# A change to a kernel

A Trainium2 kernel in raw Bass. Each change is traced through the code before it is run; then its result is given, and at the end why.

## The inputs

The reference program's inputs, by name, type and shape:

~~~text
x: float32 [8, 128, 512]
ctx_1024: float32 [8, 2048, 512]
L0_xattn_wq: float32 [512, 512]
L0_xattn_bq: float32 [512]
L0_xattn_wk: float32 [512, 512]
L0_xattn_bk: float32 [512]
L0_xattn_wv: float32 [512, 512]
L0_xattn_bv: float32 [512]
L0_xattn_wo: float32 [512, 512]
L0_xattn_bo: float32 [512]
L0_attn_Wq: float32 [1024, 512]
L0_attn_Wk: float32 [1024, 512]
L0_attn_Wv: float32 [1024, 512]
L0_attn_Wo: float32 [512, 1024]
L0_attn_lq1: float32 [16, 32]
L0_attn_lk1: float32 [16, 32]
L0_attn_lq2: float32 [16, 32]
L0_attn_lk2: float32 [16, 32]
L0_attn_rms_scale: float32 [64]
L0_ffn_gate_w: float32 [512, 8]
L0_ffn_gate_b: float32 [8]
L0_ffn_expert_w: float32 [8, 512, 512]
L0_ffn_expert_b: float32 [8, 512]
~~~

## The kernel

This version passes the check below. Parts that the changes do not touch are left out, as marked.

~~~python
from contextlib import ExitStack
import numpy as np
import concourse.bass as bass
from concourse import mybir
F32 = mybir.dt.float32
F32R = mybir.dt.float32r
BF16 = mybir.dt.bfloat16
ALU = mybir.AluOpType
ACT = mybir.ActivationFunctionType
AX = mybir.AxisListType
RMAX = bass.bass_isa.ReduceOp.max
P = 128
B = 8
D = 512
KD = D // P
KV = 2048
NB = KV // P
HD = 32
G = D // P
HG = P // HD
# ... lines 21 to 23 left out
HEADS = 16
# ... lines 25 to 30 left out
def product(nc, out, lhs, rhs, first, last):
    nc.tensor.matmul(out, lhs[0], rhs[0], start=first, stop=False)
    nc.tensor.matmul(out, lhs[0], rhs[1], start=False, stop=False)
    return nc.tensor.matmul(out, lhs[1], rhs[0], start=False, stop=last)
def f32(ap):
    return ap.bitcast(F32)
def reached(engine, sem, count):
    if not isinstance(count, int) or count > 0:
        engine.wait_ge(sem, count)
# ... lines 40 to 44 left out
class Shared:
    def __init__(self, nc, ctx):
        def sem(name):
            return ctx.enter_context(nc.semaphore(name))
        self.ident = ctx.enter_context(nc.sbuf_tensor("ident", [P, P], F32))
        self.o_st = ctx.enter_context(nc.sbuf_tensor("b_o", [P, 2, P], F32))
        base = nc.sbuf_base
        ctx.enter_context(nc.sbuf_tensor("arena", [P, 2 * KD * KV], F32))
        side = nc.sbuf_base
        ctx.enter_context(nc.sbuf_tensor("side", [P, KD * KV], F32))
# ... lines 55 to 61 left out
        self.x1 = at(0, "x1", B, D)
        self.o_sb = at(QUARTER, "o_sb", G, B, P)
# ... lines 64 to 66 left out
        self.oT = [at(QUARTER + (1 + i) * W2, f"e_oT{i}", KB, P, dt=F32R) for i in range(2)]
        self.zT = at(QUARTER + 3 * W2, "f_zT", TOK)
        self.bias = at(QUARTER, "f_eb", D)
# ... lines 70 to 74 left out
        self.wo_raw = at(KD * D, "wo_raw", KD, D, origin=side)
        self.woT = [at((2 + i) * KD * D, f"woT{i}", KD, D, dt=F32R, origin=side) for i in range(2)]
        self.o_half = [[at(KD * D + (2 * n + i) * D, f"o_half{n}{i}", G, P, dt=F32R, origin=side)
                        for i in range(2)] for n in range(2)]
# ... lines 79 to 82 left out
        self.split_done = sem("b_split_done")
        self.k_done = sem("b_k_done")
        self.v_done = sem("b_v_done")
        self.o_out = [sem(f"o_out{i}") for i in range(2)]
# ... lines 87 to 90 left out
        self.wo_hi = sem("wo_hi")
        self.wo_lo = sem("wo_lo")
        self.o_in = [sem(f"o_in{i}") for i in range(2)]
        self.bo_in = sem("bo_in")
        self.o_hi = sem("o_hi")
        self.o_lo = sem("o_lo")
        self.bo_done = sem("bo_done")
        self.y_moved = sem("y_moved")
        self.y_done = sem("y_done")
# ... lines 100 to 102 left out
class Norm:
    def __init__(self, nc, ctx, name, parts=((0, B),)):
        self.nc = nc
        self.parts = parts
        self.stats = ctx.enter_context(nc.sbuf_tensor(f"{name}_stats", [P, B, 6], F32))
        self.mv = ctx.enter_context(nc.sbuf_tensor(f"{name}_mv", [P, B, 2], F32))
        self.veps = ctx.enter_context(nc.sbuf_tensor(f"{name}_veps", [P, B], F32))
        self.root = ctx.enter_context(nc.sbuf_tensor(f"{name}_root", [P, B], F32))
        self.rstd = ctx.enter_context(nc.sbuf_tensor(f"{name}_rstd", [P, B], F32))
        self.tmp = ctx.enter_context(nc.sbuf_tensor(f"{name}_tmp", [P, B], F32))
        self.step = ctx.enter_context(nc.semaphore(f"{name}_step"))
        self.root_ready = ctx.enter_context(nc.semaphore(f"{name}_root_ready"))
# ... lines 115 to 118 left out
    def tile_stats(self, x, t):
        self.stats_of(x[:, t, :], t)
# ... lines 121 to 168 left out
def queries_and_first_chunk(nc, x, ctx_in, w, q_d, cin, kT, shared):
    with ExitStack() as ctx:
        def sb(name, shape, dt=F32):
            return ctx.enter_context(nc.sbuf_tensor(name, shape, dt))
        def sem(name):
            return ctx.enter_context(nc.semaphore(name))
        ident, w_sb, wkT, wvT, cT, v = shared.ident, shared.w_sb, shared.wkT, shared.wvT, shared.cT, shared.v
# ... lines 176 to 181 left out
        bank = [ctx.enter_context(nc.psum_tensor(f"a_ps{i}", [P, 512], F32)) for i in range(8)]
        norm = Norm(nc, ctx, "a_norm")
# ... lines 184 to 187 left out
        full = sem("a_full")
# ... lines 189 to 206 left out
        RING = len(bank)
# ... lines 208 to 242 left out
        def _(pe):
# ... lines 244 to 258 left out
            for u, (kind, i, j) in enumerate(order):
# ... lines 260 to 282 left out
                elif kind == "k":
                    if j == 0:
                        pe.wait_ge(w_lo, counted("w", 0, KD - 1))
                        pe.wait_ge(shared.split_done, counted("c", 0, 3))
# ... lines 287 to 302 left out
                last.then_inc(full, 1)
        @block.scalar
        def _(act):
            for u, (kind, i, j) in enumerate(order):
# ... lines 307 to 310 left out
                act.wait_ge(full, u + 1)
                out = bank[u % RING]
                if kind == "w":
                    nc.scalar.activation(weights[i][1][0][:, j, :], out[:, :], ACT.Copy).then_inc(w_hi, 1)
                elif kind == "c":
                    nc.scalar.activation(context_place(cT[0], i, j), two(out), ACT.Copy).then_inc(shared.hi_done, 1)
                elif kind == "x":
                    nc.scalar.activation(xT[0][:, j, i * 512:(i + 1) * 512], out[:, :], ACT.Copy).then_inc(x_hi, 1)
                elif kind == "k":
                    at = key_place(0, j, 0)
                    nc.scalar.activation(kT[:, at:at + 512], out[:, :], ACT.Identity,
                                         bias=bk[:, j:j + 1]).then_inc(shared.k_done, 1)
                elif kind == "v":
                    nc.scalar.activation(v[:, j * D:(j + 1) * D], out[:, :], ACT.Copy).then_inc(shared.v_done, 1)
                else:
# ... lines 326 to 328 left out
                    nc.scalar.activation(q_st[:, n % 4, :], out[:, :], ACT.Identity,
                                         bias=bq[:, j:j + 1]).then_inc(q_done, 1)
        @block.vector
        def _(dve):
# ... lines 333 to 336 left out
            def applied(half):
                for t in range(4 * half, 4 * half + 4):
                    norm.apply(xs[t], xs[t], t).then_inc(normed, 1)
            for u, (kind, i, j) in enumerate(order):
# ... lines 341 to 352 left out
                out = bank[u % RING]
# ... lines 354 to 357 left out
                elif kind == "c":
                    hi, lo = [context_place(a, i, j) for a in cT]
                    dve.wait_ge(shared.hi_done, count)
                    nc.vector.tensor_tensor(lo, two(out), f32(hi), ALU.subtract).then_inc(shared.split_done, 1)
                elif kind == "x":
# ... lines 363 to 374 stand in the diff
        def sem(name):
            return ctx.enter_context(nc.semaphore(name))
        SLOTS = B * G
        SLOT = 8
        CHUNK = 4
        BUFS = 7
        FIRST, LAST = SLOT, (SLOTS + 4) * SLOT + 3
        ADDS = 2 * CHUNK - 1
        MAXIMA = CHUNK * CHUNK
        TAIL = SLOTS - 4
# ... lines 385 to 398 left out
        def turned_slot(beat):
            return steps(beat, 27, SLOT, SLOTS)
        def spread_slot(beat):
            return steps(beat, 28, SLOT, SLOTS)
        def exp_step(beat):
            return steps(beat, 30, 2, SLOTS * CHUNK)
        def value_steps(beat):
            n = steps(beat, 34, 4, SLOTS * CHUNK // 2)
            return () if n is None else (2 * n, 2 * n + 1)
        def sum_slot(beat):
            return steps(beat, 40, SLOT, SLOTS)
# ... lines 410 to 419 stand in the diff
        RING, BANK, LAST_IN = {}, {}, {}
        def enter(unit, beat):
            banks = BANKS if beat < SLOTS * SLOT else BANKS - 1
            RING[unit] = len(RING)
            BANK[unit] = RING[unit] % banks
            LAST_IN[unit] = after[BANK[unit]]
            after[BANK[unit]] = unit
        after = [None] * BANKS
        for beat in range(FIRST, LAST):
            if (x0 := projected(beat)) is not None:
# ... lines 430 to 443 left out
        ident, cT, v = shared.ident, shared.cT, shared.v
        wkT, wvT = shared.wkT, shared.wvT
        ones = sb("b_ones", [P, HD])
# ... lines 447 to 451 left out
        top = sb("b_top", [P, 2, HG])
        spread = sb("b_spread", [P, HG, P])
        mb = sb("b_mb", [P, HG * P])
        acc = sb("b_acc", [P, 2, HG * P])
# ... lines 456 to 458 left out
        o_sb, x1, woT, wo_raw = shared.o_sb, shared.x1, shared.woT, shared.wo_raw
        bo = nc.alloc_sbuf_tensor_at("b_bo", [P, D], F32, offset=cin_at + 4 * 3 * D)
        o_half = [[nc.alloc_sbuf_tensor_at(f"b_o_half{n}{i}", [P, G, P], F32R, offset=cin_at + 4 * (2 * n + i) * D)[:, :, :]
                   for i in range(2)] for n in range(2)] + shared.o_half
        work = [ctx.enter_context(nc.psum_tensor(f"b_work{i}", [P, 512], F32)) for i in range(BANKS)]
# ... lines 464 to 469 stand in the diff
        work_full = sem("b_work_full")
        hi_done, split_done, k_done, v_done = shared.hi_done, shared.split_done, shared.k_done, shared.v_done
        mx_done = sem("b_mx_done")
        s_moved = sem("b_s_moved")
        top_done = sem("b_top_done")
        spread_done = sem("b_spread_done")
# ... lines 476 to 485 left out
        o_out = shared.o_out
        block = ctx.enter_context(nc.Block())
        @block.sync
        def _(sp):
# ... lines 490 to 494 left out
            def load_queries(n):
                b, g = divmod(n, G)
                sp.dma_start(q[:, n % 3, :], q_d[g, b]).then_inc(q_in[n % 3], 16)
# ... lines 498 to 501 left out
            for beat in range(FIRST, LAST):
# ... lines 503 to 511 left out
                if n is not None and n < SLOTS - 1:
                    b, g = divmod(n, G)
                    sp.wait_ge(o_done, n + 1)
                    sp.dma_start(o_d[g, b, :, :], o_st[:, n % 2, :]).then_inc(o_out[n % 2], 16)
                if beat == LATE - 7:
                    sp.wait_ge(work_full, RING["V", SLOTS - 2, CHUNK - 1] + 1)
                    sp.dma_start(x1[:, 0:4, :], x[0:4].rearrange("b p d -> p b d")).then_inc(shared.x_in[0], 16)
                    sp.wait_ge(split_done, SLOTS * CHUNK)
                    sp.dma_start(bo[:, :], w["bo"].rearrange("(a d) -> a d", a=1).broadcast_to([P, D])
                                 ).then_inc(shared.bo_in, 16)
                if beat == LATE - 3:
                    sp.wait_ge(work_full, RING["K", SLOTS - 1, G - 1] + 1)
                    sp.dma_start(shared.wo, w["wo"].rearrange("(o p) d -> p o d", p=P)).then_inc(shared.wo_in, 16)
                if beat == LATE + 2:
# ... lines 526 to 535 stand in the diff
                    for g in range(G - 1):
                        sp.dma_start(shared.o_sb[:, g, B - 1, :], o_d[g, B - 1]).then_inc(shared.o_in[1], 16)
        @block.gpsimd
        def _(pool):
            nc.gpsimd.memset(ones[:, :], 1.0).then_inc(const, 1)
            def context_lo(p, k):
# ... lines 542 to 547 stand in the diff
                nc.gpsimd.tensor_tensor(x1[:, t, :], x1[:, t, :], bo[:, :], ALU.add).then_inc(shared.bo_done, 1)
            def weight_lo(k):
                pool.wait_ge(shared.wo_hi, k + 1)
                nc.gpsimd.tensor_tensor(woT[1][:, k, :], wo_raw[:, k, :], f32(woT[0][:, k, :]),
                                        ALU.subtract).then_inc(shared.wo_lo, 1)
            def output_lo(t):
                pool.wait_ge(shared.o_hi, t + 1)
                hi, lo = o_half[t % 4]
                nc.gpsimd.tensor_tensor(lo, o_sb[:, :, t, :], f32(hi), ALU.subtract).then_inc(shared.o_lo, 1)
            def sums(n):
                m, c = divmod(n, CHUNK)
                buf = n % BUFS
                pool.wait_ge(exp_done, n + 1)
                if c == 0:
                    if m:
                        pool.wait_ge(od_full, m)
                    nc.gpsimd.tensor_tensor(acc[:, :, :], s[:, buf, 0:2, :], s[:, buf, 2:4, :],
                                            ALU.add).then_inc(sum_done, 1)
                else:
                    for i in range(2):
                        pool.wait_ge(sum_done, m * ADDS + 2 * c - 1 + i)
                        nc.gpsimd.tensor_tensor(acc[:, :, :], acc[:, :, :], s[:, buf, 2 * i:2 * i + 2, :],
                                                ALU.add).then_inc(sum_done, 1)
            for beat in range(FIRST, LAST):
                if (x0 := transposed(beat)) is not None:
                    context_lo(*x0)
                if (n := exp_step(beat)) is not None and n < TAIL * CHUNK:
                    sums(n)
                if beat < LATE:
# ... lines 577 to 593 stand in the diff
        @block.tensor
        def _(pe):
            pe.wait_ge(const, 1)
            def wait_evicted(unit):
                if unit is not None:
                    kind, m, n = unit
                    if kind == "K":
                        pe.wait_ge(k_done, m * CHUNK + n + 1)
                    elif kind == "V":
                        pe.wait_ge(v_done, m * CHUNK + n + 1)
                    elif kind == "M":
# ... lines 605 to 612 stand in the diff
                wait_evicted(LAST_IN[unit])
                return work[BANK[unit]]
            def keys(p, g):
                bank = bank_of(("K", p, g))
                if g == 0:
                    pe.wait_ge(split_done, (p + 1) * CHUNK)
                for k in range(KD):
                    last = product(nc, bank[:, :], [a[:, k, g * P:(g + 1) * P] for a in wkT],
                                   [a[:, p % 2, k, :] for a in cT], k == 0, k == KD - 1)
                last.then_inc(work_full, 1)
            def values(p, i):
# ... lines 624 to 627 left out
                last.then_inc(work_full, 1)
# ... lines 629 to 678 left out
            def turn(kind, m, src, ready, count):
# ... lines 680 to 683 left out
                last.then_inc(work_full, 1)
            def turn_weight(k):
# ... lines 686 to 689 left out
                last.then_inc(work_full, 1)
            def project_tile(t):
                bank = bank_of(("Y", t, 0))
                pe.wait_ge(shared.wo_lo, KD)
# ... lines 694 to 697 left out
                last.then_inc(work_full, 1)
# ... lines 699 to 720 left out
        def _(act):
            act.wait_ge(bias_in, 32)
            for beat in range(FIRST, LAST):
                if beat > FIRST and (x0 := projected(beat - 1)) is not None:
                    p, u = x0
                    b, c = divmod(p, CHUNK)
                    if u < CHUNK:
                        i, bank = RING["K", p, u], work[BANK["K", p, u]]
                        act.wait_ge(work_full, i + 1)
# ... lines 730 to 732 left out
                        nc.scalar.activation(kT[:, at:at + 512], bank[:, :], ACT.Identity,
                                             bias=bk[:, u:u + 1]).then_inc(k_done, 1)
                    else:
                        u -= CHUNK
                        i, bank = RING["V", p, u], work[BANK["V", p, u]]
                        act.wait_ge(work_full, i + 1)
# ... lines 739 to 742 left out
                        if step == P:
                            nc.scalar.activation(v[:, at[0]:at[0] + D], bank[:, :],
                                                 ACT.Copy).then_inc(v_done, 1)
                        else:
# ... lines 747 to 751 left out
                                out = rows[:, :, at[0]:at[0] + P]
                            nc.scalar.activation(out, bank[:, :].rearrange("p (g r) -> p g r", g=G),
                                                 ACT.Copy).then_inc(v_done, 1)
                if (m := spread_slot(beat - 1)) is not None:
                    i, bank = RING["B", m, 0], work[BANK["B", m, 0]]
# ... lines 757 to 781 stand in the diff
                    nc.scalar.activation(cT[0][:, p % 2, k, :], cin[:, 1, k % 2, :], ACT.Copy).then_inc(hi_done, 1)
                if (m := spread_slot(beat)) is not None:
                    act.wait_ge(top_done, m + 1)
                    nc.scalar.activation(spread[:, :, :], top[:, m % 2, :].rearrange("p (j o) -> p j o", o=1)
                                         .broadcast_to([P, HG, P]), ACT.Copy).then_inc(spread_done, 1)
                if (n := exp_step(beat)) is not None:
                    act.wait_ge(sub_done, n + 1)
                    part = s[:, n % BUFS, :, :].rearrange("p t n -> p (t n)")
                    nc.scalar.activation(part, part, ACT.Exp, scale=SCALE).then_inc(exp_done, 1)
                if (m := normal_slot(beat)) is not None:
                    g = m % G
                    act.wait_ge(od_free, m + 1)
                    if m >= 2:
                        act.wait_ge(o_out[m % 2], 16 * (m // 2))
                    nc.scalar.activation(o_st[:, m % 2, :], oq[:, :], ACT.Identity,
                                         bias=bv[:, g:g + 1]).then_inc(o_done, 1)
                if (n := move_step(beat)) is not None:
                    act.wait_ge(mx_done, CHUNK * (n + 1))
                    if n >= BUFS:
                        act.wait_ge(pv_done, n - BUFS + 1)
                        if (n - BUFS) // CHUNK < TAIL:
                            act.wait_ge(sum_done, sums_of(n - BUFS))
# ... lines 804 to 811 stand in the diff
                reached(dve, split_done, u - 2 + 2 * CHUNK + 1 if u >= 2 else 0)
                nc.vector.transpose(cin[:, 1, k % 2, :], cin[:, 0, k % 2, :]).then_inc(turned, 1)
# ... lines 814 to 819 stand in the diff
                    if c == 0:
                        dve.wait_ge(mb_done, m + 1)
                    nc.vector.tensor_tensor(
# ... lines 823 to 837 stand in the diff
                        dve.wait_ge(od_full, m + 1)
                    else:
                        dve.wait_ge(pv_done, (m + 1) * CHUNK)
                    sums = psO[:, P:2 * P] if m < TAIL else work[BANKS - 1][:, 0:P]
                    nc.vector.reciprocal(rD[:, :], sums).then_inc(rd_done, 1)
                    dve.wait_ge(rd_done, m + 1)
                    reached(dve, o_done, m)
                    nc.vector.tensor_tensor(oq[:, :], psO[:, 0:P], rD[:, :], ALU.mult).then_inc(od_free, 1)
                if (x0 := turned_next(beat)) is not None:
                    context_turned(*x0)
                if (n := score_step(beat)) is not None:
# ... lines 849 to 856 left out
def transpose_units(nc, pe, bank, ident, src, blocks, u, full, lo_done):
    for k in range(src.shape[2] // P):
        for o4 in range(blocks // 4):
            if u >= len(bank):
                pe.wait_ge(lo_done, u - len(bank) + 1)
            for o in range(4):
                last = nc.tensor.transpose(bank[u % len(bank)][:, o * P:(o + 1) * P],
                                           src[:, 4 * o4 + o, k * P:(k + 1) * P], ident)
# ... lines 865 to 870 stand in the diff
            return ctx.enter_context(nc.sbuf_tensor(name, shape, dt))
        self.coef = sb("e_coef", [P, HEADS, 2])
        self.rs = sb("e_rs", [P, 1])
        self.expo = sb("e_expo", [P, HEADS])
        self.three = sb("e_three", [P, HEADS])
# ... lines 876 to 882 stand in the diff
        def sem(name):
            return ctx.enter_context(nc.semaphore(name))
        ident, o_sb, woT, x1, x1T = shared.ident, shared.o_sb, shared.woT, shared.x1, shared.x1T
# ... lines 886 to 903 stand in the diff
        full = sem("c_full")
        hi_done = sem("c_hi")
# ... lines 906 to 930 stand in the diff
                                    base=0, pattern=[[-1, P]], channel_multiplier=1).then_inc(made, 1)
            nc.gpsimd.memset(consts.expo[:, :], -0.5)
# ... lines 933 to 941 stand in the diff
                pe.wait_ge(normed, 4 * half + 4)
                u = transpose_units(nc, pe, bank, ident[:, :], xn[:, 4 * half:4 * half + 4, :], 4, u, full, lo_done)
            pe.wait_ge(lam_step, 5)
            nc.tensor.matmul(psL[:, 0:HEADS], ones[:, :], lam_diag[:, :], start=True, stop=True).then_inc(lam_full, 1)
        def places():
            for half in range(2):
                for k in range(KD):
                    yield U_X + 4 * half + k, [a[:, k, half * 512:(half + 1) * 512] for a in x1T]
        @block.scalar
        def _(act):
            for n, (u, (hi, _)) in enumerate(places()):
                if u == U_X:
# ... lines 954 to 961 stand in the diff
                if u == U_X + 1:
                    norm.scalar(act, 1)
        @block.vector
        def _(dve):
            at = list(places())
            def lo(n):
                u, (hi, low) = at[n]
                dve.wait_ge(hi_done, n + 1)
                nc.vector.tensor_tensor(low, bank[u % 4][:, :], f32(hi), ALU.subtract).then_inc(lo_done, 1)
            dve.wait_ge(o_hi, 1)
            nc.vector.tensor_tensor(oT[1][:, 0:G - 1, :], o_sb[:, 0:G - 1, LAST, :], f32(oT[0][:, 0:G - 1, :]),
                                    ALU.subtract).then_inc(o_lo, 1)
# ... lines 974 to 1005 stand in the diff
                                    ALU.mult).then_inc(lam_step, 1)
            for n in range(2 * KD):
                lo(n)
# ... lines 1009 to 1014 stand in the diff
            nc.vector.tensor_copy(consts.ident_b[:, :], ident[:, :])
            nc.vector.tensor_copy(consts.mask_b[:, :, :], mask[:, :].rearrange("p (o n) -> p o n", o=1)
                                  .broadcast_to([P, HG, P]))
class SelfBuffers:
    def __init__(self, nc, ctx, wn_at, shared):
        base = nc.sbuf_base
        ctx.enter_context(nc.sbuf_tensor("wT", [P, 4 * KD * W2], F32))
        def at(start, name, *shape, dt=F32, origin=base):
            return nc.alloc_sbuf_tensor_at(name, [P, *shape], dt, offset=origin + 4 * start)[(slice(None),) * (len(shape) + 1)]
        SIZE = KD * W2
        self.wT = [[at((2 * r + i) * SIZE, f"d_wT{r}{i}", KD, W2, dt=F32R) for i in range(2)] for r in range(2)]
        self.woT = [at((2 + i) * SIZE, f"e_woT{i}", KB, D, dt=F32R) for i in range(2)]
        self.k2 = at(0, "k2_sb", 2, KB // 2, P, origin=wn_at)
        self.sm = at(KB * P, "e_sm", 2, 2, 2, KB // 2, P, origin=wn_at)
        self.q2 = shared.q2
        self.o_sb = at(5 * W2, "e_o", W2, origin=wn_at)
        self.sq = at(6 * W2, "e_sq", W2, origin=wn_at)
        self.on = at(7 * W2, "e_on", W2, origin=wn_at)
        self.oT = shared.oT
        self.xn = at(KB * P, "f_xn", B, D, origin=wn_at)
        self.ws = [at(i * SIZE, f"f_ws{i}", 2, KD, D, dt=F32R) for i in range(2)]
def load_self(sp, q2_d, k2_d, bufs, consts, b, hf):
    sp.dma_start(bufs.q2[:, hf, :, :], q2_d[b, hf, :, :, :]).then_inc(consts.qk_in[hf], 16)
    sp.dma_start(bufs.k2[:, hf, :, :], k2_d[b, hf, :, :, :]).then_inc(consts.qk_in[hf], 16)
def self_projections(nc, w, q2_d, k2_d, v2, wn, bufs, consts, shared):
    with ExitStack() as ctx:
        def sb(name, shape, dt=F32):
            return ctx.enter_context(nc.sbuf_tensor(name, shape, dt))
        def sem(name):
            return ctx.enter_context(nc.semaphore(name))
        ident, x1T = shared.ident, shared.x1T
        wT, woT = bufs.wT, bufs.woT
        st = sb("d_st", [P, 4, 512])
        bank = [ctx.enter_context(nc.psum_tensor(f"d_ps{i}", [P, 512], F32)) for i in range(8)]
        w_in = shared.wqk_in
        full = sem("d_full")
# ... lines 1051 to 1060 left out
        def _(sp):
# ... lines 1062 to 1065 left out
            sp.wait_ge(full, U_KT)
# ... lines 1067 to 1076 left out
            sp.wait_ge(full, U_V)
# ... lines 1078 to 1080 left out
        def _(pe):
# ... lines 1082 to 1084 left out
            def heads(r, u, first):
                pe.wait_ge(done, first)
                for blk in range(KB):
                    for half in range(2):
# ... lines 1089 to 1092 left out
                        last.then_inc(full, 1)
# ... lines 1094 to 1150 left out
def differential_attention_and_experts(nc, w_next, out_d, q2_d, k2_d, v2, bufs, consts, shared, norm):
    with ExitStack() as ctx:
        def sb(name, shape, dt=F32):
            return ctx.enter_context(nc.sbuf_tensor(name, shape, dt))
        def sem(name):
            return ctx.enter_context(nc.semaphore(name))
        N = KB // 2
        ident, x1 = shared.ident, shared.x1
        coef, rs, expo, three = consts.coef, consts.rs, consts.expo, consts.three
        mask_b, ident_b, qk_in = consts.mask_b, consts.ident_b, consts.qk_in
        k2, q2, woT, sm, o_sb, sq, on, oT = (bufs.k2, bufs.q2, bufs.woT, bufs.sm, bufs.o_sb, bufs.sq,
# ... lines 1162 to 1171 left out
        root = sb("e_root", [P, HEADS])
# ... lines 1173 to 1199 left out
        zT, bias, gate, gateT = shared.zT, shared.bias, shared.gate, shared.gateT
# ... lines 1201 to 1483 left out
        def _(act):
            def batch(b, front, back, out, end):
                if not front and not back and out:
                    norm.scalar(act, 0)
                for hf in range(2):
# ... lines 1489 to 1493 left out
                    def exponentials(i):
                        for j in (2 * i, 2 * i + 1):
# ... lines 1496 to 1498 left out
                            for u in range(N):
                                last = nc.scalar.activation(sm[:, hf, i, j % 2, u, :], psS[:, j, u, :], ACT.Exp,
                                                            bias=low[:, hf, j, u:u + 1], scale=-1.0,
# ... lines 1502 to 1561 left out
        def _(dve):
# ... lines 1563 to 1634 left out
            def inputs_normed(t0, t1):
                for t in range(t0, t1):
                    norm.apply(x1[:, t, :], xn[:, t, :], t).then_inc(normed_in, 1)
# ... lines 1638 to 1647 left out
            nc.vector.tensor_tensor(z[:, :, :], psW[:, 0:B * NE].rearrange("p (t e) -> p t e", t=B),
                                    gb[:, :].rearrange("p (o e) -> p o e", o=1).broadcast_to([P, B, NE]),
                                    ALU.add).then_inc(z_step, 1)
            dve.wait_ge(z_step, 1)
            nc.vector.tensor_reduce(r1[:, :], z[:, :, :], AX.X, ALU.max).then_inc(z_step, 1)
# ... lines 1653 to 1655 left out
            nc.vector.tensor_reduce(r1[:, :], z[:, :, :], AX.X, ALU.add).then_inc(z_step, 1)
# ... lines 1657 to 1659 left out
            nc.vector.tensor_tensor(z[:, :, :], z[:, :, :], over_experts(r2), ALU.mult).then_inc(z_step, 1)
            dve.wait_ge(z_step, 6)
            nc.vector.scalar_tensor_tensor(out=sel[:, :, :], in0=z[:, :, :], scalar=THRESHOLD, in1=z[:, :, :],
                                           op0=ALU.is_ge, op1=ALU.mult).then_inc(z_step, 1)
            dve.wait_ge(z_step, 7)
            nc.vector.tensor_reduce(r1[:, :], sel[:, :, :], AX.X, ALU.add).then_inc(z_step, 1)
# ... lines 1666 to 1668 left out
            nc.vector.tensor_tensor(r2[:, :], r2[:, :], r1[:, :], ALU.add).then_inc(z_step, 1)
# ... lines 1670 to 1672 left out
            nc.vector.tensor_tensor(gate[:, :, 0:NE], sel[:, :, :], over_experts(r1),
                                    ALU.mult).then_inc(z_step, 1)
            dve.wait_ge(z_step, Z_STEPS)
            for n, (kind, e, t) in enumerate(units):
# ... lines 1677 to 1682 left out
                if kind == "e":
                    nc.vector.scalar_tensor_tensor(out=x1[:, t, :], in0=bank, scalar=gate[:, t, e:e + 1],
                                                   in1=x1[:, t, :], op0=ALU.mult, op1=ALU.add).then_inc(unit_done, 1)
                else:
                    nc.vector.tensor_tensor(x1[:, t, :], bank, x1[:, t, :], ALU.add).then_inc(unit_done, 1)
def perceiver_layer(nc, x, ctx_in, wx, wa, wf, out):
    q_d = nc.dram_tensor("q_scratch", [G, B, P, P], F32).ap()
    o_d = nc.dram_tensor("o_scratch", [G, B, P, P], F32).ap()
    q2_d = nc.dram_tensor("q2_scratch", [B, 2, P, KB // 2, P], F32).ap()
    k2_d = nc.dram_tensor("k2_scratch", [B, 2, P, KB // 2, P], F32).ap()
# ... lines 1693 to 1711 stand in the diff
_XATTN = ("wq", "bq", "wk", "bk", "wv", "bv", "wo", "bo")
_ATTN = ("Wq", "Wk", "Wv", "Wo", "lq1", "lk1", "lq2", "lk2", "rms_scale")
_FFN = ("gate_w", "gate_b", "expert_w", "expert_b")
_INS = (["x", "ctx_1024"] + [f"L0_xattn_{n}" for n in _XATTN] + [f"L0_attn_{n}" for n in _ATTN]
        + [f"L0_ffn_{n}" for n in _FFN])
# ... lines 1717 to 1730 left out
~~~

## The check

Each version is built for the chip and then run in the instruction-level simulator with its race detector on. The run must end, and the outputs must be finite and agree with the reference within bounds. A version can fail by a data race, a semaphore race, a deadlock, NaN or inf, wrong values, a read of memory that it has not written, or a refusal by the build. The simulator fills memory that was never written with NaN and refuses most reads of bytes that still belong to an earlier tile. The race detector takes semaphore waits and drains, with what follows from them, as order. Queue order serves between TensorE's matmuls and transposes, except in the row-tile case below; on another engine it does not order a compute instruction's write after an earlier compute instruction's read, whatever the distance. It also counts as data races, when nothing orders them, two engines on one PSUM bank and 32-partition quadrant, reads included; two matmuls from different row tiles of one tiling mode into one bank and quadrant; and two Pool instructions in which different Q7 cores both read or both write the same 16 partitions, the cores being counted from each operand's start partition. A wait on an engine's compute instruction covers its earlier compute instructions. Most reads of SBUF or PSUM bytes last written under another tensor's name are refused, padding included.

## Change 1, to the kernel above

~~~diff
--- before.py
+++ after.py
@@ -363,12 +363,7 @@
                     hi, lo = [a[:, j, i * 512:(i + 1) * 512] for a in xT]
                     dve.wait_ge(x_hi, count)
                     nc.vector.tensor_tensor(lo, out[:, :], f32(hi), ALU.subtract).then_inc(x_lo, 1)
-def add_tile(nc, pool, shared, t):
-    pool.wait_ge(shared.bo_done, t + 1)
-    pool.wait_ge(shared.y_moved, t + 1)
-    nc.gpsimd.tensor_tensor(shared.x1[:, t, :].rearrange("p (g d) -> p g d", g=G), shared.o_sb[:, :, t, :],
-                            shared.x1[:, t, :].rearrange("p (g d) -> p g d", g=G), ALU.add).then_inc(shared.y_done, 1)
-def cross_attention(nc, x, ctx_in, w, q_d, o_d, cin, cin_at, kT, norm, shared):
+def cross_attention(nc, x, ctx_in, w, q_d, o_d, cin, cin_at, kT, norm, w_next, consts, shared):
     with ExitStack() as ctx:
         def sb(name, shape, dt=F32):
             return ctx.enter_context(nc.sbuf_tensor(name, shape, dt))
@@ -410,10 +405,10 @@
         def normal_slot(beat):
             return steps(beat, 40, SLOT, SLOTS)
         LATE = SLOTS * SLOT
-        W_BEAT = {0: LATE + 5, 1: LATE + 5, 2: LATE + 7, 3: LATE + 7}
-        O_BEAT = {0: LATE + 8, 1: LATE + 9, 2: LATE + 12, 3: LATE + 13, 4: LATE + 15, 5: LATE + 17, 6: LATE + 20}
-        Y_BEAT = {0: LATE + 12, 1: LATE + 16, 2: LATE + 19, 3: LATE + 20, 4: LATE + 21, 5: LATE + 23, 6: LATE + 25}
-        TILES = B - 1
+        W_BEAT = {0: LATE + 1, 1: LATE + 1, 2: LATE + 3, 3: LATE + 3}
+        O_BEAT = {0: LATE + 5, 1: LATE + 7, 2: LATE + 9, 3: LATE + 11, 4: LATE + 13, 5: LATE + 17, 6: LATE + 21}
+        Y_BEAT = {0: LATE + 8, 1: LATE + 12, 2: LATE + 16, 3: LATE + 18, 4: LATE + 20, 5: LATE + 23}
+        TILES, ADDED = B - 2, 4
         def late_units(table, beat):
             return [n for n, at in table.items() if at == beat]
         BANKS = 3
@@ -464,6 +459,7 @@
         psS = ctx.enter_context(nc.psum_tensor("b_psS", [P, HG, 512], F32))
         psO = ctx.enter_context(nc.psum_tensor("b_psO", [P, 512], F32))
         const = sem("b_const")
+        y_added = sem("b_y_added")
         turned = sem("b_turned")
         bias_in = sem("b_bias_in")
         q_in = [sem(f"b_q_in{i}") for i in range(3)]
@@ -526,10 +522,12 @@
                     sp.wait_ge(work_full, RING["V", SLOTS - 1, CHUNK - 1] + 1)
                     sp.dma_start(x1[:, 4:8, :], x[4:8].rearrange("b p d -> p b d")).then_inc(shared.x_in[1], 16)
                     for i in range(2):
-                        sp.wait_ge(o_out[i], 16 * G * TILES // 2)
+                        sp.wait_ge(o_out[i], 16 * G * (B - 1) // 2)
                     for g in range(G):
-                        sp.dma_start(o_sb[:, g, 0:TILES, :], o_d[g, 0:TILES].rearrange("b p t -> p b t")
+                        sp.dma_start(o_sb[:, g, 0:B - 1, :], o_d[g, 0:B - 1].rearrange("b p t -> p b t")
                                      ).then_inc(shared.o_in[0], 16)
+                    for i, name in enumerate(("lq1", "lq2", "lk1", "lk2")):
+                        sp.dma_start(consts.lam_in_sb[:, i, :], w_next[name]).then_inc(consts.lam_in, 16)
                 if n == SLOTS - 2:
                     for i in range(2):
                         sp.wait_ge(o_out[i], 16 * (SLOTS // 2 - i))
@@ -542,6 +540,10 @@
                 pool.wait_ge(hi_done, p * CHUNK + k + 1)
                 nc.gpsimd.tensor_tensor(cT[1][:, p % 2, k, :], cin[:, 1, k % 2, :], f32(cT[0][:, p % 2, k, :]),
                                         ALU.subtract).then_inc(split_done, 1)
+            def add(t):
+                pool.wait_ge(shared.y_moved, t + 1)
+                nc.gpsimd.tensor_tensor(x1[:, t, :].rearrange("p (g d) -> p g d", g=G), o_sb[:, :, t, :],
+                                        x1[:, t, :].rearrange("p (g d) -> p g d", g=G), ALU.add).then_inc(shared.y_done, 1)
             def bias(t):
                 pool.wait_ge(shared.bo_in, 16)
                 pool.wait_ge(shared.x_in[t // 4], 16)
@@ -577,17 +579,18 @@
                     continue
                 if (n := score_step(beat)) is not None:
                     pool.wait_ge(s_full, n + 1)
-                    for t in {LATE: (0, 1), LATE + 2: (2, 3), LATE + 4: (4, 5), LATE + 6: (6, 7)}.get(beat, ()):
-                        bias(t)
-                    for k in {LATE + 8: (0, 1), LATE + 10: (2, 3)}.get(beat, ()):
-                        weight_lo(k)
-                    for t in {LATE + 12: (0, 1), LATE + 14: (2, 3), LATE + 16: (4,), LATE + 18: (5,)}.get(beat, ()):
-                        output_lo(t)
-                if beat == LATE + 20:
+                    for work_of, n in {
+                            0: ((bias, 0), (bias, 1)), 2: ((weight_lo, 0), (weight_lo, 1)),
+                            4: ((weight_lo, 2), (weight_lo, 3)), 6: ((output_lo, 0), (bias, 2)),
+                            8: ((output_lo, 1), (bias, 3)), 10: ((output_lo, 2), (bias, 4)),
+                            12: ((output_lo, 3), (bias, 5)), 14: ((output_lo, 4), (bias, 6)),
+                            16: ((bias, 7), (add, 0)), 18: ((output_lo, 5), (add, 1))}[beat - LATE]:
+                        work_of(n)
+                if beat == LATE + 22:
                     output_lo(6)
             pool.wait_ge(sub_done, SLOTS * CHUNK)
-            for t in range(4):
-                add_tile(nc, pool, shared, t)
+            for t in range(2, ADDED):
+                add(t)
         def sums_of(n):
             m, c = divmod(n, CHUNK)
             return m * ADDS + 2 * c + 1
@@ -605,8 +608,10 @@
                         pe.wait_ge(top_done, m + 1)
                     elif kind == "W":
                         pe.wait_ge(shared.wo_hi, m + 1)
+                    elif kind == "Y" and m < ADDED:
+                        pe.wait_ge(shared.y_moved, m + 1)
                     elif kind == "Y":
-                        pe.wait_ge(shared.y_moved, m + 1)
+                        pe.wait_ge(y_added, m - ADDED + 1)
                     else:
                         pe.wait_ge(mb_done, m + 1)
             def bank_of(unit):
@@ -757,25 +762,6 @@
                     act.wait_ge(work_full, i + 1)
                     reached(act, sub_done, m * CHUNK)
                     nc.scalar.activation(mb[:, :], bank[:, :], ACT.Copy).then_inc(mb_done, 1)
-                for k in late_units(W_BEAT, beat - 1):
-                    i, bank = RING["W", k, 0], work[BANK["W", k, 0]]
-                    act.wait_ge(work_full, i + 1)
-                    nc.scalar.activation(wo_raw[:, k, :], bank[:, :], ACT.Copy)
-                    nc.scalar.activation(woT[0][:, k, :], bank[:, :], ACT.Copy).then_inc(shared.wo_hi, 1)
-                for t in late_units(Y_BEAT, beat - 1):
-                    i, bank = RING["Y", t, 0], work[BANK["Y", t, 0]]
-                    act.wait_ge(work_full, i + 1)
-                    nc.scalar.activation(o_sb[:, :, t, :], bank[:, :].rearrange("p (g d) -> p g d", g=G),
-                                         ACT.Copy).then_inc(shared.y_moved, 1)
-                for t in late_units(O_BEAT, beat):
-                    act.wait_ge(shared.o_in[0], 16 * G)
-                    if t >= 4:
-                        act.wait_ge(work_full, RING["Y", t - 4, 0] + 1)
-                    elif t >= 2:
-                        act.wait_ge(shared.wo_lo, KD)
-                    else:
-                        act.wait_ge(shared.bo_done, B)
-                    nc.scalar.activation(o_half[t % 4][0], o_sb[:, :, t, :], ACT.Copy).then_inc(shared.o_hi, 1)
                 if (x0 := transposed(beat)) is not None:
                     p, k = x0
                     act.wait_ge(turned, (p - 2) * CHUNK + k + 1)
@@ -804,8 +790,40 @@
                     nc.scalar.activation(s[:, n % BUFS, :, :].rearrange("p t (j q) -> p t j q", j=HG),
                                          psS[:, :, :].rearrange("p j (t q) -> p t j q", t=CHUNK),
                                          ACT.Copy).then_inc(s_moved, 1)
+                for k in late_units(W_BEAT, beat - 1):
+                    i, bank = RING["W", k, 0], work[BANK["W", k, 0]]
+                    act.wait_ge(work_full, i + 1)
+                    nc.scalar.activation(wo_raw[:, k, :], bank[:, :], ACT.Copy)
+                    nc.scalar.activation(woT[0][:, k, :], bank[:, :], ACT.Copy).then_inc(shared.wo_hi, 1)
+                for t in [t for t in late_units(Y_BEAT, beat - 1) if t < ADDED]:
+                    i, bank = RING["Y", t, 0], work[BANK["Y", t, 0]]
+                    act.wait_ge(work_full, i + 1)
+                    nc.scalar.activation(o_sb[:, :, t, :], bank[:, :].rearrange("p (g d) -> p g d", g=G),
+                                         ACT.Copy).then_inc(shared.y_moved, 1)
+                for t in late_units(O_BEAT, beat):
+                    act.wait_ge(shared.o_in[0], 16 * G)
+                    if t >= 4:
+                        act.wait_ge(work_full, RING["Y", t - 4, 0] + 1)
+                    elif t >= 2:
+                        act.wait_ge(shared.wo_lo, KD)
+                    else:
+                        act.wait_ge(shared.bo_done, B)
+                    nc.scalar.activation(o_half[t % 4][0], o_sb[:, :, t, :], ACT.Copy).then_inc(shared.o_hi, 1)
+            act.wait_ge(consts.lam_step, 2)
+            nc.scalar.activation(consts.lam_e[:, :], consts.lam_s[:, :], ACT.Exp).then_inc(consts.lam_exp, 1)
+            nc.scalar.activation(norm.root[:, :], ident[:, 0:B], ACT.Sqrt)
         @block.vector
         def _(dve):
+            def reduce_maximum(m):
+                i, bank = RING["M", m, 0], work[BANK["M", m, 0]]
+                dve.wait_ge(work_full, i + 1)
+                reached(dve, spread_done, m - 1)
+                nc.vector.tensor_reduce(top[:, m % 2, :], bank[:, :].rearrange("p (j k) -> p j k", j=HG),
+                                        AX.X, ALU.max).then_inc(top_done, 1)
+            def add_tile(t):
+                dve.wait_ge(work_full, RING["Y", t, 0] + 1)
+                dve.wait_ge(shared.bo_done, t + 1)
+                nc.vector.tensor_tensor(x1[:, t, :], work[BANK["Y", t, 0]][:, :], x1[:, t, :], ALU.add).then_inc(y_added, 1)
             def context_turned(p, k):
                 u = (p - 2) * CHUNK + k
                 dve.wait_ge(shared.raw_in[k % 2], 16 * 4 * (u // 2 + 1))
@@ -814,6 +832,8 @@
             dve.wait_ge(bias_in, 32)
             context_turned(2, 0)
             for beat in range(FIRST, LAST):
+                if (m := spread_slot(beat)) == SLOTS - 1:
+                    reduce_maximum(m)
                 if (n := exp_step(beat)) is not None:
                     m, c = divmod(n, CHUNK)
                     dve.wait_ge(s_moved, n + 1)
@@ -823,15 +843,22 @@
                         s[:, n % BUFS, :, :], s[:, n % BUFS, :, :],
                         mb[:, :].rearrange("p (o n) -> p o n", o=1).broadcast_to([P, CHUNK, HG * P]),
                         ALU.subtract).then_inc(sub_done, 1)
-                if (m := spread_slot(beat)) is not None:
-                    i, bank = RING["M", m, 0], work[BANK["M", m, 0]]
-                    dve.wait_ge(work_full, i + 1)
-                    reached(dve, spread_done, m - 1)
-                    nc.vector.tensor_reduce(top[:, m % 2, :], bank[:, :].rearrange("p (j k) -> p j k", j=HG),
-                                            AX.X, ALU.max).then_inc(top_done, 1)
+                if (m := spread_slot(beat)) is not None and m < SLOTS - 1:
+                    reduce_maximum(m)
                 if (m := normal_slot(beat)) is not None:
                     if m == SLOTS - 1:
+                        for t in range(ADDED, TILES):
+                            add_tile(t)
+                        dve.wait_ge(consts.lam_in, 16 * 4)
+                        nc.vector.tensor_tensor(consts.lam_p[:, :, :], consts.lam_in_sb[:, 0:2, :],
+                                                consts.lam_in_sb[:, 2:4, :], ALU.mult).then_inc(consts.lam_step, 1)
                         for t in range(2):
+                            dve.wait_ge(shared.y_done, t + 1)
+                            norm.tile_stats(x1, t)
+                        dve.wait_ge(consts.lam_step, 1)
+                        nc.vector.tensor_reduce(consts.lam_s[:, :], consts.lam_p[:, :, :], AX.X,
+                                                ALU.add).then_inc(consts.lam_step, 1)
+                        for t in range(2, ADDED):
                             dve.wait_ge(shared.y_done, t + 1)
                             norm.tile_stats(x1, t)
                     if m < TAIL:
@@ -865,6 +892,17 @@
             last.then_inc(full, 1)
             u += 1
     return u
+class Lambda:
+    def __init__(self, nc, ctx):
+        def sb(name, shape):
+            return ctx.enter_context(nc.sbuf_tensor(name, shape, F32))
+        self.lam_in_sb = sb("c_lam_in", [HEADS, 4, HD])
+        self.lam_p = sb("c_lam_p", [HEADS, 2, HD])
+        self.lam_s = sb("c_lam_s", [HEADS, 2])
+        self.lam_e = sb("c_lam_e", [HEADS, 8])[:, 0:2]
+        self.lam_in = ctx.enter_context(nc.semaphore("c_lam_in_s"))
+        self.lam_step = ctx.enter_context(nc.semaphore("c_lam_step"))
+        self.lam_exp = ctx.enter_context(nc.semaphore("c_lam_exp"))
 class SelfConstants:
     def __init__(self, nc, ctx):
         def sb(name, shape, dt=F32):
@@ -876,7 +914,7 @@
         self.mask_b = sb("e_mask_b", [P, HG, P], BF16)
         self.ident_b = sb("e_ident_b", [P, P], BF16)
         self.qk_in = [ctx.enter_context(nc.semaphore(f"e_qk_in{i}")) for i in range(2)]
-def output_projection(nc, w_next, wn, norm, consts, shared):
+def output_projection(nc, w_next, wn, norm, lam, consts, shared):
     with ExitStack() as ctx:
         def sb(name, shape, dt=F32):
             return ctx.enter_context(nc.sbuf_tensor(name, shape, dt))
@@ -886,18 +924,13 @@
         oT = [sb(f"c_oT{i}", [P, G, P], F32R) for i in range(2)]
         o_st = shared.o_st
         xn = sb("c_xn", [P, B, D])
-        lam_in_sb = sb("c_lam_in", [HEADS, 4, HD])
-        lam_p = sb("c_lam_p", [HEADS, 2, HD])
-        lam_s = sb("c_lam_s", [HEADS, 2])
-        lam_e = sb("c_lam_e", [HEADS, 2])
         lam_d = sb("c_lam_d", [HEADS, 1])
         lam_diag = sb("c_lam_diag", [HEADS, HEADS])
         ones = sb("c_ones", [HEADS, P])
         mask = sb("c_mask", [P, P])
         psL = ctx.enter_context(nc.psum_tensor("c_psL", [P, 512], F32))
-        lam_in = sem("c_lam_in_s")
-        lam_step = sem("c_lam_step")
-        lam_exp = sem("c_lam_exp")
+        rs_in = sem("c_rs_in")
+        lam_step, lam_e = lam.lam_step, lam.lam_e
         lam_full = sem("c_lam_full")
         made = sem("c_made")
         bank = [ctx.enter_context(nc.psum_tensor(f"c_ps{i}", [P, 512], F32)) for i in range(4)]
@@ -906,25 +939,21 @@
         lo_done = sem("c_lo")
         o_hi = sem("c_o_hi")
         o_lo = sem("c_o_lo")
-        LAST, THERE = B - 1, 4
+        LAST, THERE = B - 1, B - 2
         normed = sem("c_normed")
-        U_X = 1
+        U_X = 2
         block = ctx.enter_context(nc.Block())
         @block.sync
         def _(sp):
-            for i, name in enumerate(("lq1", "lq2", "lk1", "lk2")):
-                sp.dma_start(lam_in_sb[:, i, :], w_next[name]).then_inc(lam_in, 16)
             with nc.allow_non_contiguous_dma(reason="64 numbers"):
                 for i in range(2):
                     sp.dma_start(consts.rs[64 * i:64 * i + 64, :], w_next["rms_scale"].rearrange("(d a) -> d a", a=1)
-                                 ).then_inc(lam_in, 16)
+                                 ).then_inc(rs_in, 16)
             for i, name in enumerate(("Wq", "Wk")):
                 sp.dma_start(wn[:, i, :, :], w_next[name].rearrange("(o p) d -> p o d", p=P)
                              ).then_inc(shared.wqk_in[i], 16)
         @block.gpsimd
         def _(pool):
-            for t in range(THERE, LAST):
-                add_tile(nc, pool, shared, t)
             nc.gpsimd.memset(mask[:, :], 0.0).then_inc(made, 1)
             pool.wait_ge(made, 1)
             nc.gpsimd.affine_select(out=mask[:, :], in_=mask[:, :], compare_op=ALU.is_ge, fill=MASKED,
@@ -933,9 +962,13 @@
             nc.gpsimd.memset(consts.three[:, :], 3.0)
         @block.tensor
         def _(pe):
+            for g in range(G):
+                last = product(nc, bank[0][:, :], [a[:, g, :] for a in shared.o_half[THERE % 4 - 2]],
+                               [a[:, g, :] for a in woT], g == 0, g == G - 1)
+            last.then_inc(full, 1)
             pe.wait_ge(o_lo, 2)
             for g in range(G):
-                last = product(nc, bank[0][:, :], [a[:, g, :] for a in oT], [a[:, g, :] for a in woT], g == 0, g == G - 1)
+                last = product(nc, bank[1][:, :], [a[:, g, :] for a in oT], [a[:, g, :] for a in woT], g == 0, g == G - 1)
             last.then_inc(full, 1)
             u = U_X
             for half in range(2):
@@ -954,8 +987,6 @@
                     act.wait_ge(shared.o_in[1], 16 * (G - 1))
                     nc.scalar.activation(oT[0][:, 0:G - 1, :], o_sb[:, 0:G - 1, LAST, :], ACT.Copy).then_inc(o_hi, 1)
                     nc.scalar.activation(oT[0][:, G - 1, :], o_st[:, 1, :], ACT.Copy).then_inc(o_hi, 1)
-                    act.wait_ge(lam_step, 2)
-                    nc.scalar.activation(lam_e[:, :], lam_s[:, :], ACT.Exp).then_inc(lam_exp, 1)
                     norm.scalar(act, 0)
                 act.wait_ge(full, u + 1)
                 nc.scalar.activation(hi, bank[u % 4][:, :], ACT.Copy).then_inc(hi_done, 1)
@@ -974,32 +1005,22 @@
             dve.wait_ge(o_hi, 2)
             nc.vector.tensor_tensor(oT[1][:, G - 1, :], o_st[:, 1, :], f32(oT[0][:, G - 1, :]),
                                     ALU.subtract).then_inc(o_lo, 1)
-            for t in range(2, THERE):
-                dve.wait_ge(shared.y_done, t + 1)
-                norm.tile_stats(x1, t)
-            dve.wait_ge(lam_in, 16 * 6)
-            nc.vector.tensor_tensor(lam_p[:, :, :], lam_in_sb[:, 0:2, :], lam_in_sb[:, 2:4, :],
-                                    ALU.mult).then_inc(lam_step, 1)
-            dve.wait_ge(lam_step, 1)
-            nc.vector.tensor_reduce(lam_s[:, :], lam_p[:, :, :], AX.X, ALU.add).then_inc(lam_step, 1)
-            nc.vector.memset(ones[:, :], 1.0).then_inc(lam_step, 1)
             norm.vector(dve, 0)
             norm.done(dve, 0)
-            for t in range(THERE):
+            for t in range(B // 2):
                 norm.apply(x1[:, t, :], xn[:, t, :], t).then_inc(normed, 1)
-            for t in range(THERE, LAST):
-                dve.wait_ge(shared.y_done, t + 1)
+            for t in range(B // 2, THERE):
                 norm.tile_stats(x1, t)
-            dve.wait_ge(shared.bo_done, B)
-            dve.wait_ge(full, 1)
-            nc.vector.tensor_tensor(x1[:, LAST, :], bank[0][:, :], x1[:, LAST, :], ALU.add).then_inc(lo_done, 1)
-            dve.wait_ge(lo_done, 1)
-            norm.tile_stats(x1, LAST)
+            for t in range(THERE, B):
+                dve.wait_ge(full, t - THERE + 1)
+                nc.vector.tensor_tensor(x1[:, t, :], bank[t - THERE][:, :], x1[:, t, :], ALU.add).then_inc(lo_done, 1)
+                dve.wait_ge(lo_done, t - THERE + 1)
+                norm.tile_stats(x1, t)
             norm.vector(dve, 1)
             norm.done(dve, 1)
             for t in range(B // 2, B):
                 norm.apply(x1[:, t, :], xn[:, t, :], t).then_inc(normed, 1)
-            dve.wait_ge(lam_exp, 1)
+            nc.vector.memset(ones[:, :], 1.0).then_inc(lam_step, 1)
             nc.vector.tensor_tensor(lam_d[:, :], lam_e[:, 1:2], lam_e[:, 0:1], ALU.subtract).then_inc(lam_step, 1)
             dve.wait_ge(lam_step, 4)
             nc.vector.tensor_scalar(lam_diag[:, :], ident[0:HEADS, 0:HEADS], lam_d[:, 0:1], None,
@@ -1009,6 +1030,7 @@
             dve.wait_ge(lam_full, 1)
             nc.vector.memset(consts.coef[:, :, 0:1], 1.0)
             nc.vector.tensor_scalar(consts.coef[:, :, 1], psL[:, 0:HEADS], -LAMBDA_INIT, None, ALU.add)
+            dve.wait_ge(rs_in, 32)
             nc.vector.tensor_scalar(consts.rs[:, :], consts.rs[:, :], float(0.5 * (1.0 - LAMBDA_INIT) * np.sqrt(2 * HD)), None,
                                     ALU.mult)
             dve.wait_ge(made, 2)
@@ -1693,19 +1715,20 @@
     with ExitStack() as ctx:
         shared = Shared(nc, ctx)
         norm_2 = Norm(nc, ctx, "c_norm", ((0, B // 2), (B // 2, B)))
+        lam = Lambda(nc, ctx)
         with ExitStack() as inner:
             cin_at = nc.sbuf_base
             cin = inner.enter_context(nc.sbuf_tensor("cin", [P, 2, 2, D], F32))
             kT = inner.enter_context(nc.sbuf_tensor("b_kT", [P, G * KV], F32))
             queries_and_first_chunk(nc, x, ctx_in, wx, q_d, cin, kT, shared)
-            cross_attention(nc, x, ctx_in, wx, q_d, o_d, cin, cin_at, kT, norm_2, shared)
+            cross_attention(nc, x, ctx_in, wx, q_d, o_d, cin, cin_at, kT, norm_2, wa, lam, shared)
         norm = Norm(nc, ctx, "ffn_norm", ((0, B - 2), (B - 2, B)))
         v2 = shared.v2
         with ExitStack() as late:
             consts = SelfConstants(nc, late)
             wn_at = nc.sbuf_base
             wn = late.enter_context(nc.sbuf_tensor("wn", [P, 2, KB, D], F32))
-            output_projection(nc, wa, wn, norm_2, consts, shared)
+            output_projection(nc, wa, wn, norm_2, lam, consts, shared)
             bufs = SelfBuffers(nc, late, wn_at, shared)
             self_projections(nc, wa, q2_d, k2_d, v2, wn, bufs, consts, shared)
             differential_attention_and_experts(nc, wf, out, q2_d, k2_d, v2, bufs, consts, shared, norm)
~~~

### Trace

1. The diff in order:
- Module-level `add_tile` goes; `cross_attention` takes `w_next, consts`.
- `W_BEAT`, `O_BEAT` and `Y_BEAT` are retimed; `TILES, ADDED = B - 2, 4`, so there are six Y units.
- New semaphore `y_added`.
- sync: the `o_out` bound is 16·4·7/2 as before (old `TILES` was 7). `o_sb` still takes 7 tiles, and four lambda loads into `consts.lam_in_sb` are added.
- Pool: local `add(t)`; the bias, weight, output and add work is re-interleaved over `beat - LATE`; `output_lo(6)` moves to LATE+22; `add(2)` and `add(3)` come at the end.
- tensor: Y units 4 and up wait on `y_added`.
- scalar: the W, Y and O blocks move to the end of the beat; `Exp` on `lam_s` and `Sqrt` into `norm.root` are added.
- vector: `reduce_maximum` goes first for the last slot; `add_tile` for tiles 4 and 5; lambda product and sum; stats for tiles 0 to 3.
- New class `Lambda`, allocated outside `inner`.
- `output_projection`: tile 6 goes to bank 0, tile 7 to bank 1, `U_X = 2`, `rs_in`, and the `lam_exp` wait is removed.

2. Size of `Lambda`. It adds 128 + 64 + 2 + 8 floats, 808 bytes before padding, now live beside `kT` and `s`. Several allocations of `cross_attention` are left out, so the total cannot be formed.

3. Beats of the Pool table. `score_step` is left out. The old table reached LATE+18, and exp begins at 30 and the turned maximum at 27; a start at 20 with stride 2 ends at 20 + 8·SLOTS − 2 = LATE+18. Keys 0, 2, ..., 18 match that. The list holds biases 0 to 7, weights 0 to 3, outputs 0 to 5 and adds 0 and 1. `output_lo(6)` follows at LATE+22.

4. First trips of Pool after LATE.
- Beat LATE: `bias(0)`, `bias(1)`; each does `.then_inc(shared.bo_done, 1)`, so `bo_done` = 2.
- Beat LATE+2: `weight_lo(0)`, `weight_lo(1)`, waiting for `wo_hi` ≥ 1 and 2. W units 0 and 1 are at LATE+1, and scalar evicts them at the end of LATE+2. Does scalar need Pool for that? It waits `work_full` only, and no Pool output from this table stands before it in the printed lines.
- Beat LATE+4: `weight_lo(2)`, `weight_lo(3)`, after the eviction at scalar's LATE+4. `wo_lo` = 4.
- Beat LATE+6: `output_lo(0)` first, and only then `bias(2)`.

5. What does `output_lo(0)` wait for? `pool.wait_ge(shared.o_hi, t + 1)`, so `o_hi` ≥ 1. The increment comes from scalar's O block, for t = 0 at LATE+5. Its waits are `act.wait_ge(shared.o_in[0], 16 * G)` and, as t < 2, the last branch: `act.wait_ge(shared.bo_done, B)`, that is `bo_done` ≥ 8.

6. Can `bo_done` reach 8 before that? Its printed increment is in `bias(t)`, one per call on Pool. Before `output_lo(0)` only two calls were made. The other six come later in Pool's own stream: `bias(2)` at +6 behind `output_lo(0)`, `bias(3)` at +8, `bias(4)` at +10, `bias(5)` at +12, `bias(6)` at +14, `bias(7)` at +16. Pool's wait stands ahead of them and a later instruction does not pass it; the Trainium skill on PSUM describes the GpSimd queue as strict FIFO. The value stays 2. Scalar waits for 8, Pool waits for scalar: a closed cycle of two waits.

7. Might another line break the cycle? The old Pool order did all eight biases at LATE to LATE+6 and the first `output_lo` at LATE+12, so the same scalar wait was met. The new O block is printed in full and keeps `B`. The vector `add_tile` waits on `bo_done` and increments only `y_added`. `o_hi` for t = 0 has no earlier source, since t = 0 is the first in `O_BEAT`. Nothing opens it.

8. Why the wait is 8 at all: `bo` lies at `cin_at + 4 * 3 * D`, and local `o_half[1][1]` at `cin_at + 4 * (2 + 1) * D`, the same 2048 bytes. `output_lo(1)` at +8 writes there, and `bias(3)` to `bias(7)` would then read `bo` from it under another name. The new interleave is thus wrong at a second place, but that one is never reached.

9. Bank waits on tensor. Y4 is at +20 and Y5 at +23, with two banks after LATE. If Y5 falls into Y4's bank it waits `y_added` ≥ 1, which vector gives at normal slot LATE+32. Vector's earlier subtractions need `s_moved`; the last move, n, needs `pv_done` ≥ n − 6. That is c = 0 of slot SLOTS−2, whose value steps are at 34 + 8(SLOTS−2) = LATE+18, ahead of Y5. This makes no cycle by itself.

10. Lambda chain. Vector gives `lam_step` 1 (product) and 2 (sum); scalar waits 2 and takes `Exp`. In the next section `memset(ones)` makes 3, `lam_d` 4, `lam_diag` 5, and tensor waits 5. The counts agree. `lam_e` is read there without `lam_exp`; its order rests on the end of `cross_attention`'s `nc.Block()`, whose mechanics the Trainium skill does not state. `lam_in` counts 4·16 = 64 and vector waits 64; `rs_in` gets 32 and 32 is awaited.

11. Tile 6 in `output_projection`. `shared.o_half[6 % 4 - 2]` is `shared.o_half[0]`, which is local index 2, where `output_lo(6)` writes. Vector waits `full` ≥ 1 for bank 0 and ≥ 2 for bank 1, and `U_X = 2` continues the count. `lo_done` takes one per tile, matching u − 4 + 1 for later bank reuse at u = 4 (needs 1). This part is consistent.

12. Weighing. The wait cycle of steps 5 and 6 is certain on every schedule: Pool holds at `o_hi` ≥ 1 with `bo_done` = 2, scalar at `bo_done` ≥ 8. The overlay of `bo` comes later and is hidden by it. The space total is open but grows by under 1 KiB. The forecast is that the run stops near LATE+6 in a deadlock between Pool and scalar, with the other engines then starved.

Verdict before the run: it deadlocks (chance of passing: 3 in 100).

### Result

The version deadlocked.

~~~text
DeadlockException: Deadlock detected!
simulate(): machine quiescent with 43 timeline(s) still parked — deadlock:
  core 0 I-10569: parked on SemWait { wait: SyncWait { sync_type: semaphore, id: 162, ant_name: Some("b_s_moved"), wait_mode: sem_ge_imm, wait_value: Some(122), wait_reg: None }, receive_overhead_ns: 29 }
  core 0 I-13109: parked on SemWait { wait: SyncWait { sync_type: semaphore, id: 124, ant_name: Some("bo_done"), wait_mode: sem_ge_imm, wait_value: Some(8), wait_reg: None }, receive_overhead_ns: 8 }
[cut]
~~~

## Trying a fix

Steps 5 and 6 found it: I-13109 waits for `bo_done` 8 while Pool's order supplies 2; 41 waits are cut. Step 8's overlay is guarded by that 8; with it kept, all biases must precede `output_lo(0)`.

~~~diff
--- before.py
+++ after.py
@@ -582,8 +582,9 @@
                     for work_of, n in {
                             0: ((bias, 0), (bias, 1)), 2: ((weight_lo, 0), (weight_lo, 1)),
-                            4: ((weight_lo, 2), (weight_lo, 3)), 6: ((output_lo, 0), (bias, 2)),
-                            8: ((output_lo, 1), (bias, 3)), 10: ((output_lo, 2), (bias, 4)),
-                            12: ((output_lo, 3), (bias, 5)), 14: ((output_lo, 4), (bias, 6)),
-                            16: ((bias, 7), (add, 0)), 18: ((output_lo, 5), (add, 1))}[beat - LATE]:
+                            4: ((weight_lo, 2), (weight_lo, 3), (bias, 2), (bias, 3)),
+                            6: ((bias, 4), (bias, 5), (bias, 6), (bias, 7), (output_lo, 0)),
+                            8: ((output_lo, 1),), 10: ((output_lo, 2),),
+                            12: ((output_lo, 3),), 14: ((output_lo, 4),),
+                            16: ((add, 0),), 18: ((output_lo, 5), (add, 1))}[beat - LATE]:
                         work_of(n)
                 if beat == LATE + 22:
~~~

Pool now gives eight `bo_done` increments before it waits for `o_hi`, so scalar passes and `output_lo(1)` follows every read of `bo`. Pool needs `s_full` 122 at LATE+6; the parked wait for `s_moved` 122 is likely tensor's next score, so that count was reached. No count or space changes. The untested later code, including the order across blocks and the Y4 and Y5 bank waits, is the remaining risk. Chance of passing: 77 in 100.

The patched version passed the check.

The run confirms that the cycle is gone and that later code passes the check; the patched version was not run on a chip. It cures the fault, giving up the interleaving of biases 2 to 7 with output work in Pool's stream. "all biases must precede `output_lo(0)`" holds only while scalar's wait covers t = 0; `bo` is overlaid first by `output_lo(1)`. The forecast's "likely tensor" guessed at left-out score lines.

## Why change 1 failed

The deciding rule comes from the code: a wait for a full count deadlocks when some of its increments stand, in the producer's stream, behind a wait on a result that the waiter gives only afterwards, directly or through another engine. Before the change, Pool ran every `bias` by LATE + 6 and the first `output_lo` at LATE + 12, which protected these lines. A chip would hang too, since nothing can raise either semaphore (not run).

The trace in hindsight. The forecast of a deadlock was right; steps 5 and 6 decided it, and the message confirms the scalar half.

Step 8's overlay recounts correctly, both tensors at `cin_at + 4 * 3 * D`, but it is no second fault of its own: while scalar's wait stands, `output_lo(1)` cannot run until `bo_done` is 8. It would bite only if that wait were dropped or lowered with nothing in its place. The same wait also orders `add` after the biases, which step 8 leaves out.

Step 2's space doubt is settled, as the version was built and simulated. Step 3 inferred `score_step` from left-out lines; the failing version's build already indexed the table without error. The passing run met no deadlock at step 9 and no race at step 10, but it does not show which bank Y5 takes.

To carry over. When one engine's work is re-interleaved, check each all-done wait on another engine, such as `wait_ge(bo_done, B)`: all B increments must stand, in the producer's stream, before its first wait on what that engine gives afterwards, directly or through another engine. If such a wait also guards an overlay, find which write needs it before moving it.
